# A change to a kernel

A Trainium2 kernel in raw Bass. Each change is traced through the code before it is run; then its result is given, and at the end why.

## The inputs

From the reference program:

~~~python
kernel_name = 'mk_conv_seq_d1_conv_nchw128_1a1f66'
_drawn_inputs = setup_inputs
def setup_inputs(seed: int = 0):
    np.random.seed(seed)
    _w = jnp.asarray
    def _rec_inputs():
        import jax
        import jax.numpy as jnp
        _gk = jax.random.key(seed)
        x = -0.0003957 + 1 * jax.random.normal(jax.random.fold_in(_gk, 1), (32, 128, 56, 56), jnp.float32)
        return x
    x = _rec_inputs()
    def _L0_conv_setup():
        import jax, jax.numpy as jnp
        import numpy as np
        POOL_K = 8
        THRESH = 0.05
        EPS = 1e-05
        def _round_ste(x):
            return x + jax.lax.stop_gradient(jnp.round(x) - x)
        def _quant_act_uint(x, scale, bits):
            n = 2.0 ** bits - 1.0
            return jnp.clip(_round_ste(x / scale), 0.0, n) * scale
        def _quant_weight_per_oc(w, bits):
            n = 2.0 ** (bits - 1) - 1.0
            s = jnp.max(jnp.abs(w), axis=(1, 2, 3), keepdims=True) / n
            return jnp.clip(_round_ste(w / s), -n, n) * s
        def _conv(x, w):
            return jax.lax.conv_general_dilated(x, w, window_strides=(1, 1), padding=((1, 1), (1, 1)), dimension_numbers=('NCHW', 'OIHW', 'NCHW'))
        def _predictor_mask(x):
            B, C, H, W = x.shape
            pooled = x.reshape(B, C, H // POOL_K, POOL_K, W // POOL_K, POOL_K).mean(axis=(3, 5))
            m = pooled >= THRESH
            m = jnp.repeat(jnp.repeat(m, POOL_K, axis=2), POOL_K, axis=3)
            return jax.lax.stop_gradient(m)
        key = jax.random.key(seed)
        k1, k2, k3 = jax.random.split(key, 3)
        x = jax.random.normal(k1, (32, 128, 56, 56), jnp.float32)
        w_high = jax.random.normal(k2, (128, 128, 3, 3), jnp.float32) * 0.05
        w_low = jax.random.normal(k3, (128, 128, 3, 3), jnp.float32) * 0.05
        return {'x': x, 'w_high': w_high, 'w_low': w_low, 'act_scale_high': jnp.float32(0.02), 'act_scale_low': jnp.float32(0.04)}
    _L0_conv_all = _L0_conv_setup()
    _L0_conv_in = {k: v for k, v in _L0_conv_all.items() if k in ('w_high', 'w_low', 'act_scale_high', 'act_scale_low', )}
    del _L0_conv_all
    return {
        "x": x,
        "L0_conv_w_high": _L0_conv_in["w_high"],
        "L0_conv_w_low": _L0_conv_in["w_low"],
        "L0_conv_act_scale_high": _L0_conv_in["act_scale_high"],
        "L0_conv_act_scale_low": _L0_conv_in["act_scale_low"],
    }
def setup_inputs(seed=0):
    import zlib
    import numpy as np
    out = dict(_drawn_inputs(seed))
    spreads = {}
    factors = {}
    for name, (base, spread) in spreads.items():
        noise = np.random.default_rng([zlib.crc32(name.encode()), seed]).standard_normal(out[name].shape)
        drawn = base * np.exp(spread * noise) if base else spread * noise
        out[name] = jnp.asarray(drawn.astype(out[name].dtype))
    for name, factor in factors.items():
        out[name] = (out[name] * factor).astype(out[name].dtype)
    return out
~~~

## The kernel

This version passes the check below. Parts that the changes do not touch are left out, as marked.

~~~python
from contextlib import ExitStack
import concourse.bass as bass
from concourse import mybir
ALU = mybir.AluOpType
ACT = mybir.ActivationFunctionType
AX = mybir.AxisListType
F32 = mybir.dt.float32
F16 = mybir.dt.float16
I16 = mybir.dt.int16
POOL = 8
THRESH = 0.05
EPS = 1e-5
TAPS = 9
BITS = {"h": (8, 8), "l": (4, 4)}
def conv_program(nc, x, w_high, w_low, scales, y):
    B, C, H, W = x.shape
    OC = w_high.shape[0]
    P = 128
    assert C == P and OC == P and H == 56 and W == 56 and B % 2 == 0 and B >= 6
    BY, BX = H // POOL, W // POOL
    HW = H * W
    PITCH = W + 2
    EVEN = (H // 2 + 1) * PITCH + 4
    PLANE = 2 * EVEN
    PAIRS = H // 2
    BAND = ((0, 8), (8, 8), (16, 4), (20, 8))
    BANDS = len(BAND)
    N_MAX = 8 * W
    assert N_MAX <= 512 and sum(count for _, count in BAND) == PAIRS
    SUMS = PAIRS * PITCH + 2
    CUT = (0, 3, BY)
    PART = [(CUT[q], CUT[q + 1]) for q in range(2)]
    FAST = (2, 3)
    FAST_AT = BAND[FAST[0]][0]
    FAST_PAIRS = PAIRS - FAST_AT
    FAST_SUMS = FAST_PAIRS * PITCH + 2
    MATS = TAPS + 12
    G21, G01, GP, GM = TAPS, TAPS + 3, TAPS + 6, TAPS + 9
    FIRST_MATS = TAPS + 6
    BORDERS = 8
    TILES = 3
    xd = x.rearrange("b c h w -> b c (h w)")
    yd = y.rearrange("b c h w -> b c (h w)")
    with ExitStack() as ctx:
        def sb(name, shape, dt):
            return ctx.enter_context(nc.sbuf_tensor(name, shape, dt))
        def sem(name):
            return ctx.enter_context(nc.semaphore(name))
        psum = ctx.enter_context(nc.psum_tensor("psum", [P, 8, 512], F32))
        BANK = [{"A": 4 * s, "B": 4 * s + 1, "T": 4 * s + 2,
# ... lines 51 to 53 left out
        rounded = {k: [sb(f"rounded_{k}{p}", [P, HW], I16) for p in range(2)] for k in "hl"}
        clipped = {k: sb(f"clipped_{k}", [P, HW], F16) for k in "hl"}
# ... lines 56 to 64 left out
        mask = {k: [sb(f"mask_{k}{p}", [P, BY, W], F16) for p in range(2)] for k in "hl"}
        shared = [sb(f"shared{s}", [P, N_MAX], F32) for s in range(2)]
        middle = {b: sb(f"middle{b}", [P, 2, BAND[b][1] * W], F32) for b in FAST}
        outer_taps = {k: sb(f"outer_taps_{k}", [P, 3, C], F16) for k in "hl"}
        half_taps = {k: sb(f"half_taps_{k}", [P, 3, C], F16) for k in "hl"}
        neg_out_scale = sb("neg_out_scale", [P, 1], F32)
        wraw = {k: sb(f"wraw_{k}", [P, TAPS, C], F32) for k in "hl"}
        wint = sb("wint", [P, TAPS, C], I16)
        wq = {k: sb(f"wq_{k}", [P, MATS, C], F16) for k in "hl"}
        wT = {k: sb(f"wT_{k}", [P, MATS, OC], F16) for k in "hl"}
        ident = sb("ident", [P, P], F16)
        zero = sb("zero", [P, 1], F16)
        warm = sb("warm", [P, 1], F16)
        act_scales_sb = sb("act_scales", [P, 2], F32)
        act_scale = {k: act_scales_sb[:, j:j + 1] for j, k in enumerate("lh")}
        inv_act = {k: sb(f"inv_act_{k}", [P, 1], F32) for k in "hl"}
        eps_int = {k: sb(f"eps_int_{k}", [P, 1], I16) for k in "hl"}
        q_eps = {k: sb(f"q_eps_{k}", [P, 1], F32) for k in "hl"}
        neg_q_eps = {k: sb(f"neg_q_eps_{k}", [P, 1], F32) for k in "hl"}
        w_max = {k: sb(f"w_max_{k}", [P, 1], F32) for k in "hl"}
        w_scale = {k: sb(f"w_scale_{k}", [P, 1], F32) for k in "hl"}
        w_inv = {k: sb(f"w_inv_{k}", [P, 1], F32) for k in "hl"}
        ones = sb("ones", [P, 1], F16)
        one = sb("one", [P, 1], F32)
        out_scale = {k: sb(f"out_scale_{k}", [P, 1], F32) for k in "hl"}
        inv_high = sb("inv_high", [P, 1], F32)
        ratio = sb("ratio", [P, 1], F32)
        eps_sum = {k: sb(f"eps_sum_{k}", [P, 1], F32) for k in "hl"}
        bias_part = {k: sb(f"bias_part_{k}", [P, 1], F32) for k in "hl"}
        bias = sb("bias", [P, 1], F32)
        s_scales = sem("scales_loaded")
        s_w = {k: sem(f"w_loaded_{k}") for k in "hl"}
        s_ident = sem("ident_ready")
        s_chain = {e: sem(f"setup_chain_{e}") for e in ("vector", "gpsimd")}
        s_w_inv = {k: sem(f"w_inv_ready_{k}") for k in "hl"}
        s_act = sem("act_scales_ready")
        s_border = [sem(f"borders_ready{p}") for p in range(2)]
        s_w_sum = {k: sem(f"w_sum_ready_{k}") for k in "hl"}
        s_eps_sum = {k: sem(f"eps_sum_ready_{k}") for k in "hl"}
# ... lines 104 to 106 left out
        s_wq = {k: sem(f"wq_ready_{k}") for k in "hl"}
        s_wt = {k: sem(f"w_transposed_{k}") for k in "hl"}
        s_wT = {k: sem(f"wT_ready_{k}") for k in "hl"}
# ... lines 110 to 113 left out
        s_mask = {k: sem(f"mask_ready_{k}") for k in "hl"}
        s_round = {k: sem(f"rounded_ready_{k}") for k in "hl"}
        s_clip = {k: sem(f"clipped_ready_{k}") for k in "hl"}
        s_plane = {k: sem(f"plane_ready_{k}") for k in "hl"}
        s_outer = sem("outer_differences_ready")
        s_inner = sem("inner_differences_ready")
        s_middle = sem("middle_sums_ready")
        s_neg = sem("neg_out_scale_ready")
        s_taps = {k: sem(f"tap_sums_ready_{k}") for k in "hl"}
        s_rowsum = {k: sem(f"rowsum_ready_{k}") for k in "hl"}
        s_low = sem("low_product")
        s_low_inner = sem("low_inner_products")
        s_scaled = sem("low_scaled")
# ... lines 127 to 131 left out
        block = ctx.enter_context(nc.Block())
        def rows(flat, at, stride, count):
            return bass.AP(flat.tensor, flat.offset + at, [list(flat.ap[0]), [stride, count], [1, W]])
        PRODUCTS = {"T": ((None, 3),), "A": ((0, 0), (2, G21)), "B": ((1, G01), (3, 6)),
                    "M1": ((None, GP),), "M2": (("d1-d2", GM),), "M0": (("d0-d2", 0),), "M3": (("d3-d1", 6),)}
        def moving(k, p, band, row, dx):
            t0, count = BAND[band]
            j = "lh".index(k)
            if row == "d1-d2":
                return rows(inner[p][:, j, :], (t0 - FAST_AT) * PITCH + 1 + dx, PITCH, count)
            if row in ("d0-d2", "d3-d1"):
                return rows(outer[p][:, j, int(row == "d0-d2"), :], (t0 - FAST_AT) * PITCH + 1 + dx, PITCH, count)
            if row is None:
                return rows(rowsum[k][p], t0 * PITCH + 1 + dx, PITCH, count)
            return rows(plane[k][p], (1 - row % 2) * EVEN + (t0 + row // 2) * PITCH + 1 + dx, PITCH, count)
        def columns(band):
            return BAND[band][1] * W
        def fast_index(n, band):
            return len(FAST) * (n - 1) + FAST.index(band)
        def prepared(n, q=1):
            return n + 1 + q
        def first_image(n):
            return isinstance(n, int) and n == 0
        def fast(n, band):
            return band in FAST and not first_image(n)
        def early(n):
            return isinstance(n, int) and n < 2
        def over_images(eng, body):
            body(0, 0, 2)
            body(0, 1, 2)
            with eng.Fori(1, B // 2 - 1) as i:
                body(i, 0, 2)
                body(i, 1, 2)
            body(B // 2 - 1, 0, 1)
            body(B // 2 - 1, 1, 0)
        TURN_BANKS = {"l": (3, 7, 3), "h": (4, 5, 3)}
        TURNS = ((0, 8), (8, FIRST_MATS), (FIRST_MATS, MATS))
        w_sum = {"l": psum[:, 3, 0:1], "h": psum[:, 7, 0:1]}
        def setup_link(eng, name):
            count = [0]
            def link(ins):
                count[0] += 1
                ins.then_inc(s_chain[name], 1)
                eng.wait_ge(s_chain[name], count[0])
            return link
        @block.sync
        def _(sp):
# ... lines 179 to 195 left out
            PARTS = ((0, half), (half, HW))
# ... lines 197 to 220 left out
        def _(pool):
            nc.gpsimd.memset(zero[:, :], 0.0).then_inc(s_ident, 1)
            nc.gpsimd.memset(ones[:, :], 1.0).then_inc(s_ident, 1)
            nc.gpsimd.memset(one[:, :], 1.0).then_inc(s_ident, 1)
            nc.gpsimd.memset(ident[:, :], 0.0).then_inc(s_ident, 1)
            pool.wait_ge(s_ident, 4)
            nc.gpsimd.affine_select(out=ident[:, :], in_=ident[:, :], compare_op=ALU.not_equal, fill=1.0,
                                    base=0, pattern=[[-1, P]], channel_multiplier=1).then_inc(s_ident, 1)
            pool.wait_ge(s_act, 1)
            def borders(p):
                for k in "lh":
# ... lines 232 to 235 left out
                    for part in (flat[:, 0:2], sides, flat[:, last:EVEN + PITCH + 2],
# ... lines 237 to 241 left out
                        nc.gpsimd.tensor_scalar(part, src.to_broadcast(shape), neg_q_eps[k][:, 0:1], 1.0, ALU.add,
                                                ALU.mult).then_inc(s_border[p], 1)
            link = setup_link(pool, "gpsimd")
            borders(0)
            for k in "lh":
                pool.wait_ge(s_w_inv[k], 1)
                nc.gpsimd.tensor_tensor(out_scale[k][:, :], w_scale[k][:, :], act_scale[k], ALU.mult
                                        ).then_inc(s_out_scales, 1)
            borders(1)
            pool.wait_ge(s_out_scales, 2)
            for k in "lh":
                pool.wait_ge(s_eps_sum[k], 1)
                link(nc.gpsimd.tensor_tensor(bias_part[k][:, :], eps_sum[k][:, :], out_scale[k][:, :], ALU.mult))
            nc.gpsimd.tensor_tensor(bias[:, :], bias_part["h"][:, :], bias_part["l"][:, :], ALU.add
                                    ).then_inc(s_bias, 1)
        @block.tensor
        def _(pe):
            pe.wait_ge(s_ident, 5)
            def turn_weights(k, m):
                t0, t1 = TURNS[m]
                bank = psum[:, TURN_BANKS[k][m], :].bitcast(F16)
                for t in range(t0, t1):
                    last = nc.tensor.transpose(bank[:, (t - t0) * OC:(t - t0 + 1) * OC], wq[k][:, t, :], ident[:, :])
                last.then_inc(s_wt[k], 1)
            def sum_weights(k):
                pe.wait_ge(s_wT[k], 2)
                for t in range(TAPS):
                    last = nc.tensor.matmul(w_sum[k], wT[k][:, t, :], ones[:, :], start=(t == 0), stop=(t == TAPS - 1))
                last.then_inc(s_w_sum[k], 1)
            def products(k, p, band, tile):
                out = psum[:, BANK[band % 2][tile], 0:columns(band)]
                parts = [(row, mat + dx, dx) for row, mat in PRODUCTS[tile] for dx in range(3)]
                for j, (row, mat, dx) in enumerate(parts):
                    last = nc.tensor.matmul(out, wT[k][:, mat, :], moving(k, p, band, row, dx),
                                            start=(k == "l" and j == 0), stop=(j == len(parts) - 1),
                                            skip_group_check=True)
                return last
            def wait_prepared(signal, n, band):
                if first_image(n):
                    pe.wait_ge(signal, 1 if band == 0 else 2)
                elif band == 0:
                    pe.wait_ge(signal, prepared(n))
            def low(n, p, band):
                g = BANDS * n + band
                new = not (first_image(n) and band < 2)
                wait_prepared(s_rowsum["l"], n, band)
                if new:
                    pe.wait_ge(s_shared, g - 1)
                if fast(n, band):
                    if early(n):
                        pe.wait_ge(s_wT["l"], 3)
                        pe.wait_ge(s_wT["h"], 3)
                    products("l", p, band, "M1")
                    pe.wait_ge(s_inner, n)
                    products("l", p, band, "M2").then_inc(s_low_inner, 1)
                    pe.wait_ge(s_outer, n)
                    pe.wait_ge(s_out, 2 * g - 2)
                    products("l", p, band, "M0")
                    products("l", p, band, "M3").then_inc(s_low, 1)
                else:
                    products("l", p, band, "T")
                    if new:
                        pe.wait_ge(s_out, 2 * g - 2)
                    products("l", p, band, "A")
                    products("l", p, band, "B").then_inc(s_low, 1)
            def high(n, p, band):
                g = BANDS * n + band
                wait_prepared(s_rowsum["h"], n, band)
                if fast(n, band):
                    pe.wait_ge(s_scaled_inner, fast_index(n, band) + 1)
                    products("h", p, band, "M1").then_inc(s_high, 1)
                    products("h", p, band, "M2")
                    pe.wait_ge(s_scaled, g + 1)
                    products("h", p, band, "M0").then_inc(s_high, 1)
                    products("h", p, band, "M3").then_inc(s_high, 1)
                else:
                    pe.wait_ge(s_scaled, g + 1)
                    for tile in "TAB":
                        products("h", p, band, tile).then_inc(s_high, 1)
            pe.wait_ge(s_wq["l"], 3)
            turn_weights("l", 0)
            turn_weights("l", 1)
            def body(i, p, _):
                n = 2 * i + p
                if early(n):
                    pe.wait_ge(s_border[p], BORDERS)
                for pair in range(BANDS // 2):
                    if first_image(n) and pair == 0:
                        pe.wait_ge(s_wT["l"], 2)
                        low(n, p, 0)
                        pe.wait_ge(s_wq["h"], 3)
                        turn_weights("h", 0)
                        turn_weights("h", 1)
                        sum_weights("l")
                        sum_weights("h")
                        high(n, p, 0)
                        low(n, p, 1)
                        high(n, p, 1)
                    else:
                        low(n, p, 2 * pair)
                        low(n, p, 2 * pair + 1)
                        high(n, p, 2 * pair)
                        high(n, p, 2 * pair + 1)
                    if first_image(n):
                        k = "lh"[pair]
                        pe.wait_ge(s_wq[k], 5)
                        if k == "l":
                            pe.wait_ge(s_eps_sum["l"], 1)
                        else:
                            pe.wait_ge(s_wT["l"], 3)
                        turn_weights(k, 2)
            over_images(pe, body)
        def elements(q):
            if q is None:
                return slice(0, HW)
            return slice(PART[q][0] * POOL * W, PART[q][1] * POOL * W)
        @block.scalar
        def _(act):
            def quantise(k, i, p, q):
                n = 2 * i + p
                if first_image(n):
                    part = elements(q)
                    if q == 0:
                        act.wait_ge(s_x_start, 16)
                    else:
                        act.wait_ge(s_x[p], 16)
                else:
                    part = slice(q * HW // 2, (q + 1) * HW // 2)
                    if q == 0:
                        act.wait_ge(s_x[p], 16 * i + 16)
                        if not early(n):
                            act.wait_ge(s_clip[k], prepared(n - 2))
                nc.scalar.activation(rounded[k][p][:, part], xbuf[p][:, part], ACT.Relu,
                                     scale=inv_act[k][:, 0:1]).then_inc(s_round[k], 1)
            def masks(n, p, q=None):
                a0, a1 = (0, BY) if q is None else PART[q]
                act.wait_ge(s_chosen, prepared(n, 1 if q is None else q))
                for k, sign, offset in (("l", -1.0, one[:, 0:1]), ("h", 1.0, 0.0)):
                    if not early(n):
                        act.wait_ge(s_plane[k], prepared(n - 2))
                    nc.scalar.activation(mask[k][p][:, a0:a1, :].rearrange("p a (b x) -> p (a b) x", x=POOL),
                                         chosen[:, a0 * BX:a1 * BX].unsqueeze(2).to_broadcast([P, (a1 - a0) * BX, POOL]),
                                         ACT.Identity, scale=sign, bias=offset).then_inc(s_mask[k], 1)
            def turned_weights(k, m):
                t0, t1 = TURNS[m]
                act.wait_ge(s_wt[k], m + 1)
                bank = psum[:, TURN_BANKS[k][m], :].bitcast(F16)
                nc.scalar.copy(wT[k][:, t0:t1, :], bank[:, 0:(t1 - t0) * OC].rearrange("p (t o) -> p t o", o=OC)
                               ).then_inc(s_wT[k], 1)
            act.wait_ge(s_ident, 4)
            nc.scalar.activation(warm[:, :], zero[:, :], ACT.Relu)
            act.wait_ge(s_act, 1)
            quantise("l", 0, 0, 0)
            quantise("h", 0, 0, 0)
            masks(0, 0, 0)
            for m in range(2):
                turned_weights("l", m)
            quantise("l", 0, 0, 1)
            quantise("h", 0, 0, 1)
            for m in range(2):
                turned_weights("h", m)
            def scale_banks(bank, count, band):
                banks = psum[:, bank:bank + count, 0:columns(band)]
                return nc.scalar.activation(banks, banks, ACT.Identity, scale=ratio[:, 0:1])
            def low_scaled(n, band):
                g = BANDS * n + band
                first = BANK[band % 2]["A"]
                if first_image(n) and band == 0:
                    act.wait_ge(s_ratio, 1)
                if fast(n, band):
                    act.wait_ge(s_low_inner, fast_index(n, band) + 1)
                    scale_banks(first + 2, 2, band).then_inc(s_scaled_inner, 1)
                    act.wait_ge(s_low, g + 1)
                    scale_banks(first, 2, band).then_inc(s_scaled, 1)
                else:
                    act.wait_ge(s_low, g + 1)
                    scale_banks(first, 3, band).then_inc(s_scaled, 1)
            def shared_tile(n, band):
                g = BANDS * n + band
                if first_image(n) and band == 0:
                    act.wait_ge(s_bias, 1)
                act.wait_ge(s_high, TILES * g + 1)
                nc.scalar.activation(shared[band % 2][:, 0:columns(band)], psum[:, BANK[band % 2]["T"], 0:columns(band)],
                                     ACT.Identity, bias=bias[:, 0:1], scale=out_scale["h"][:, 0:1]
                                     ).then_inc(s_shared, 1)
            def body(i, p, ahead):
                n = 2 * i + p
                if first_image(n):
                    low_scaled(n, 0)
                    for k in "lh":
                        act.wait_ge(s_w_sum[k], 1)
                        nc.scalar.activation(eps_sum[k][:, :], w_sum[k], ACT.Identity, scale=q_eps[k][:, 0:1]
                                             ).then_inc(s_eps_sum[k], 1)
                    masks(0, 0, 1)
                    shared_tile(n, 0)
                    quantise("l", 0, 1, 0)
                    quantise("l", 0, 1, 1)
                    low_scaled(n, 1)
                    quantise("h", 0, 1, 0)
                    shared_tile(n, 1)
                    quantise("h", 0, 1, 1)
                    turned_weights("l", 2)
                    masks(1, 1)
                    for q in range(2):
                        quantise("l", 1, 0, q)
                    low_scaled(n, 2)
                    low_scaled(n, 3)
                    shared_tile(n, 2)
                    shared_tile(n, 3)
                    for q in range(2):
                        quantise("h", 1, 0, q)
                    turned_weights("h", 2)
                    return
                if ahead > 0:
                    masks(n + 1, 1 - p)
                if ahead > 1:
                    quantise("l", i + 1, p, 0)
                low_scaled(n, 0)
                if ahead > 1:
                    quantise("l", i + 1, p, 1)
                low_scaled(n, 1)
                shared_tile(n, 0)
                if ahead > 1:
                    quantise("h", i + 1, p, 0)
                shared_tile(n, 1)
                if ahead > 1:
                    quantise("h", i + 1, p, 1)
                low_scaled(n, 2)
                low_scaled(n, 3)
                shared_tile(n, 2)
                shared_tile(n, 3)
            over_images(act, body)
        @block.vector
        def _(dve):
            link = setup_link(dve, "vector")
            def act_scales():
                dve.wait_ge(s_scales, 16)
                for k in "lh":
                    top = 2.0 ** BITS[k][0] - 1.0
# ... lines 481 to 486 left out
                    else:
                        last.then_inc(s_act, 1)
            def weights(k):
                dve.wait_ge(s_w[k], 16)
                link(nc.vector.tensor_reduce(w_max[k][:, :], wraw[k][:, :, :].rearrange("p t c -> p (t c)"), AX.X,
                                             ALU.max, apply_absolute_value=True))
                link(nc.vector.tensor_scalar(w_scale[k][:, :], w_max[k][:, :], 1.0 / (2.0 ** (BITS[k][1] - 1) - 1.0),
                                             None, ALU.mult))
                nc.vector.reciprocal(w_inv[k][:, :], w_scale[k][:, :]).then_inc(s_w_inv[k], 1)
                dve.wait_ge(s_w_inv[k], 1)
                top = 2.0 ** (BITS[k][1] - 1) - 1.0
                link(nc.vector.tensor_scalar(wint[:, :, :], wraw[k][:, :, :], w_inv[k][:, 0:1], None, ALU.mult))
                nc.vector.tensor_scalar(wq[k][:, 0:TAPS, :], wint[:, :, :], top, -top,
                                        ALU.min, ALU.max).then_inc(s_wq[k], 1)
                dve.wait_ge(s_wq[k], 1)
                for at, of in ((G21, 6), (G01, 0)):
                    nc.vector.tensor_tensor(wq[k][:, at:at + 3, :], wq[k][:, of:of + 3, :], wq[k][:, 3:6, :],
                                            ALU.subtract).then_inc(s_wq[k], 1)
            def fast_weights(k):
                dve.wait_ge(s_wq[k], 1)
                nc.vector.tensor_tensor(outer_taps[k][:, :, :], wq[k][:, 0:3, :], wq[k][:, 6:9, :], ALU.add
                                        ).then_inc(s_taps[k], 1)
                nc.vector.tensor_scalar(half_taps[k][:, :, :], wq[k][:, 3:6, :], 0.5, None, ALU.mult
                                        ).then_inc(s_taps[k], 1)
                dve.wait_ge(s_taps[k], 2)
                for at, op in ((GP, ALU.add), (GM, ALU.subtract)):
                    nc.vector.scalar_tensor_tensor(wq[k][:, at:at + 3, :], outer_taps[k][:, :, :], 0.5,
                                                   half_taps[k][:, :, :], ALU.mult, op).then_inc(s_wq[k], 1)
            def low_ratio():
                dve.wait_ge(s_out_scales, 2)
                link(nc.vector.reciprocal(inv_high[:, :], out_scale["h"][:, :]))
                nc.vector.tensor_tensor(ratio[:, :], out_scale["l"][:, :], inv_high[:, :], ALU.mult
                                        ).then_inc(s_ratio, 1)
                nc.vector.tensor_scalar(neg_out_scale[:, :], out_scale["h"][:, :], -1.0, None, ALU.mult
                                        ).then_inc(s_neg, 1)
            def pool_blocks(i, p, q=None):
                n = 2 * i + p
                a0, a1 = (0, BY) if q is None else PART[q]
                if first_image(n) and q == 0:
                    dve.wait_ge(s_x_start, 16)
                else:
                    dve.wait_ge(s_x[p], 16 * i + 16)
                nc.vector.tensor_reduce(
                    pooled[:, a0 * BX:a1 * BX].rearrange("p (a b) -> p a b", b=BX),
                    xbuf[p][:, elements(q)].rearrange("p (a y b x) -> p a b y x", y=POOL, b=BX, x=POOL),
                    AX.XY, ALU.add).then_inc(s_pooled, 1)
            def choose(n, q=None):
                a0, a1 = (0, BY) if q is None else PART[q]
                dve.wait_ge(s_pooled, prepared(n, 1 if q is None else q))
                if not first_image(n):
                    for k in "hl":
                        dve.wait_ge(s_mask[k], prepared(n - 1))
                nc.vector.tensor_scalar(chosen[:, a0 * BX:a1 * BX], pooled[:, a0 * BX:a1 * BX], 1.0 / POOL ** 2, THRESH,
                                        ALU.mult, ALU.is_ge).then_inc(s_chosen, 1)
            def clip(k, n, p, q=None):
                dve.wait_ge(s_round[k], 2 * n + 2 if q is None else q + 1)
                nc.vector.tensor_scalar(clipped[k][:, elements(q)], rounded[k][p][:, elements(q)],
                                        2.0 ** BITS[k][0] - 1.0, q_eps[k][:, 0:1], ALU.min, ALU.subtract
                                        ).then_inc(s_clip[k], 1)
            def apply_mask(k, n, p, q=None):
                a0, a1 = (0, BY) if q is None else PART[q]
                dve.wait_ge(s_clip[k], prepared(n, 1 if q is None else q))
                dve.wait_ge(s_mask[k], prepared(n, 1 if q is None else q))
                if not early(n):
                    dve.wait_ge(s_high, TILES * BANDS * (n - 1))
                flat = plane[k][p]
                to = bass.AP(flat.tensor, flat.offset + a0 * POOL // 2 * PITCH + 2,
                             [list(flat.ap[0]), [PITCH, (a1 - a0) * POOL // 2], [EVEN + PITCH, 2], [1, W]])
                nc.vector.tensor_tensor(
                    to, clipped[k][:, elements(q)].rearrange("p (r s w) -> p r s w", s=2, w=W),
                    mask[k][p][:, a0:a1, :].unsqueeze(2).to_broadcast([P, a1 - a0, POOL, W]),
                    ALU.mult).then_inc(s_plane[k], 1)
            def row_sums(k, n, p, q=None):
                a0, a1 = (0, BY) if q is None else PART[q]
                at, size = a0 * POOL // 2 * PITCH, (a1 - a0) * POOL // 2 * PITCH + 2
                if early(n):
                    dve.wait_ge(s_border[p], BORDERS)
                dve.wait_ge(s_plane[k], prepared(n, 1 if q is None else q))
                flat = plane[k][p]
                nc.vector.tensor_tensor(rowsum[k][p][:, at:at + size], flat[:, at:at + size],
                                        flat[:, EVEN + PITCH + at:EVEN + PITCH + at + size], ALU.add
                                        ).then_inc(s_rowsum[k], 1)
            def inner_differences(n, p):
                at = FAST_AT * PITCH
                for k in "lh":
                    dve.wait_ge(s_plane[k], prepared(n))
                nc.vector.tensor_tensor(inner[p][:, :, :], planes[p][:, :, at:at + FAST_SUMS],
                                        planes[p][:, :, EVEN + PITCH + at:EVEN + PITCH + at + FAST_SUMS],
                                        ALU.subtract).then_inc(s_inner, 1)
            def outer_differences(n, p):
                at = FAST_AT * PITCH
                for k in "lh":
                    dve.wait_ge(s_plane[k], prepared(n))
                def pick(first, second):
                    both = planes[p][:, :, :]
                    return bass.AP(both.tensor, both.offset + at + first,
                                   [list(both.ap[0]), list(both.ap[1]), [second - first, 2], [1, FAST_SUMS]])
                nc.vector.tensor_tensor(outer[p][:, :, :, :], pick(PITCH, EVEN), pick(0, EVEN + PITCH), ALU.subtract
                                        ).then_inc(s_outer, 1)
# ... lines 586 to 590 left out
            def by_rows(flat):
                return flat.rearrange("p (t w) -> p t w", w=W)
            def out_rows(n, p, band):
                g = BANDS * n + band
                common = [shared[band % 2][:, 0:columns(band)] for _ in range(2)]
                dve.wait_ge(s_shared, g + 1)
                if fast(n, band):
                    f = fast_index(n, band)
                    dve.wait_ge(s_high, TILES * g + 2)
                    for e, scale in enumerate((neg_out_scale, out_scale["h"])):
                        nc.vector.scalar_tensor_tensor(middle[band][:, e, :], tile(band, "M2"), scale[:, 0:1],
                                                       common[e], ALU.mult, ALU.add).then_inc(s_middle, 1)
                    common = [middle[band][:, e, :] for e in range(2)]
                for e in range(2):
                    dve.wait_ge(s_high, TILES * g + 2 + e)
                    if fast(n, band):
                        dve.wait_ge(s_middle, 2 * f + 1 + e)
                    nc.vector.scalar_tensor_tensor(y_rows(p, band, e), by_rows(tile(band, "AB"[e])),
                                                   out_scale["h"][:, 0:1], by_rows(common[e]), ALU.mult, ALU.add
                                                   ).then_inc(s_out, 1)
# ... lines 611 to 615 left out
            apply_mask("l", 0, 0, 0)
            row_sums("l", 0, 0, 0)
            weights("h")
            clip("h", 0, 0, 0)
            apply_mask("h", 0, 0, 0)
            row_sums("h", 0, 0, 0)
            low_ratio()
            pool_blocks(0, 0, 1)
            choose(0, 1)
            for k in "lh":
# ... lines 626 to 629 left out
            def body(i, p, ahead):
                n = 2 * i + p
                m, mp = n + 1, 1 - p
                if first_image(n):
                    pool_blocks(0, 1)
                    out_rows(n, p, 0)
                    choose(1)
                    clip("l", m, mp)
                    clip("h", m, mp)
                    out_rows(n, p, 1)
                    for k in "lh":
                        fast_weights(k)
                    pool_blocks(1, 0)
                    choose(2)
                    apply_mask("l", m, mp)
                    row_sums("l", m, mp)
                    out_rows(n, p, 2)
                    apply_mask("h", m, mp)
                    row_sums("h", m, mp)
                    out_rows(n, p, 3)
                    inner_differences(m, mp)
                    outer_differences(m, mp)
                    return
                if ahead > 0:
                    clip("l", m, mp)
                    clip("h", m, mp)
                    apply_mask("l", m, mp)
                    apply_mask("h", m, mp)
                    row_sums("l", m, mp)
                if not early(n):
                    dve.wait_ge(s_stored[p], 32 * i)
                out_rows(n, p, 0)
                if ahead > 0:
                    row_sums("h", m, mp)
                    inner_differences(m, mp)
                out_rows(n, p, 1)
                if ahead > 0:
                    outer_differences(m, mp)
                if ahead > 1:
                    pool_blocks(i + 1, p)
                    choose(n + 2)
                out_rows(n, p, 2)
                out_rows(n, p, 3)
            over_images(dve, body)
def kernel(x, L0_conv_w_high, L0_conv_w_low, L0_conv_act_scale_high, L0_conv_act_scale_low):
# ... lines 675 to 679 left out
    for name, a in (("x", x), ("w_high", L0_conv_w_high), ("w_low", L0_conv_w_low),
                    ("scales", np.tile(np.stack([L0_conv_act_scale_low, L0_conv_act_scale_high]), (128, 1)))):
# ... lines 682 to 685 left out
        args.append(nc.dram_tensor(name, a.shape, mybir.dt.from_np(a.dtype), kind="ExternalInput").ap())
    b, _, h, w = arrays["x"].shape
    y = nc.dram_tensor("y", (b, arrays["w_high"].shape[0], h, w), F32, kind="ExternalOutput").ap()
# ... lines 689 to 692 left out
~~~

## The check

Each version is built for the chip and then run in the instruction-level simulator with its race detector on. The run must end, and the outputs must be finite and agree with the reference within bounds. A version can fail by a data race, a semaphore race, a deadlock, NaN or inf, wrong values, a read of memory that it has not written, or a refusal by the build. The simulator fills memory that was never written with NaN and refuses most reads of bytes that still belong to an earlier tile.

## Change 1, to the kernel above

~~~diff
--- before.py
+++ after.py
@@ -30,13 +30,13 @@
     SUMS = PAIRS * PITCH + 2
     CUT = (0, 3, BY)
     PART = [(CUT[q], CUT[q + 1]) for q in range(2)]
-    FAST = (2, 3)
+    FAST = (3,)
     FAST_AT = BAND[FAST[0]][0]
     FAST_PAIRS = PAIRS - FAST_AT
     FAST_SUMS = FAST_PAIRS * PITCH + 2
-    MATS = TAPS + 12
-    G21, G01, GP, GM = TAPS, TAPS + 3, TAPS + 6, TAPS + 9
-    FIRST_MATS = TAPS + 6
+    G1, G0, G21, G01, G2, GP, GM = range(0, 21, 3)
+    MATS = 21
+    FIRST_MATS = 15
     BORDERS = 8
     TILES = 3
     xd = x.rearrange("b c h w -> b c (h w)")
@@ -65,14 +65,12 @@
         mask = {k: [sb(f"mask_{k}{p}", [P, BY, W], F16) for p in range(2)] for k in "hl"}
         shared = [sb(f"shared{s}", [P, N_MAX], F32) for s in range(2)]
         middle = {b: sb(f"middle{b}", [P, 2, BAND[b][1] * W], F32) for b in FAST}
-        outer_taps = {k: sb(f"outer_taps_{k}", [P, 3, C], F16) for k in "hl"}
-        half_taps = {k: sb(f"half_taps_{k}", [P, 3, C], F16) for k in "hl"}
         neg_out_scale = sb("neg_out_scale", [P, 1], F32)
         wraw = {k: sb(f"wraw_{k}", [P, TAPS, C], F32) for k in "hl"}
         wint = sb("wint", [P, TAPS, C], I16)
-        wq = {k: sb(f"wq_{k}", [P, MATS, C], F16) for k in "hl"}
+        wq = {k: sb(f"wq_{k}", [P, TAPS, C], F16) for k in "hl"}
         wT = {k: sb(f"wT_{k}", [P, MATS, OC], F16) for k in "hl"}
-        ident = sb("ident", [P, P], F16)
+        ident = {v: sb(f"ident{j}", [P, P], F16) for j, v in enumerate((1.0, -1.0, 0.5, -0.5))}
         zero = sb("zero", [P, 1], F16)
         warm = sb("warm", [P, 1], F16)
         act_scales_sb = sb("act_scales", [P, 2], F32)
@@ -119,7 +117,6 @@
         s_inner = sem("inner_differences_ready")
         s_middle = sem("middle_sums_ready")
         s_neg = sem("neg_out_scale_ready")
-        s_taps = {k: sem(f"tap_sums_ready_{k}") for k in "hl"}
         s_rowsum = {k: sem(f"rowsum_ready_{k}") for k in "hl"}
         s_low = sem("low_product")
         s_low_inner = sem("low_inner_products")
@@ -132,8 +129,8 @@
         block = ctx.enter_context(nc.Block())
         def rows(flat, at, stride, count):
             return bass.AP(flat.tensor, flat.offset + at, [list(flat.ap[0]), [stride, count], [1, W]])
-        PRODUCTS = {"T": ((None, 3),), "A": ((0, 0), (2, G21)), "B": ((1, G01), (3, 6)),
-                    "M1": ((None, GP),), "M2": (("d1-d2", GM),), "M0": (("d0-d2", 0),), "M3": (("d3-d1", 6),)}
+        PRODUCTS = {"T": ((None, G1),), "A": ((0, G0), (2, G21)), "B": ((1, G01), (3, G2)),
+                    "M1": ((None, GP),), "M2": (("d1-d2", GM),), "M0": (("d0-d2", G0),), "M3": (("d3-d1", G2),)}
         def moving(k, p, band, row, dx):
             t0, count = BAND[band]
             j = "lh".index(k)
@@ -164,9 +161,24 @@
                 body(i, 1, 2)
             body(B // 2 - 1, 0, 1)
             body(B // 2 - 1, 1, 0)
-        TURN_BANKS = {"l": (3, 7, 3), "h": (4, 5, 3)}
-        TURNS = ((0, 8), (8, FIRST_MATS), (FIRST_MATS, MATS))
-        w_sum = {"l": psum[:, 3, 0:1], "h": psum[:, 7, 0:1]}
+        SUMMED = {}
+        for dx in range(3):
+            SUMMED[G1 + dx] = ((3 + dx, 1.0),)
+            SUMMED[G0 + dx] = ((dx, 1.0),)
+            SUMMED[G2 + dx] = ((6 + dx, 1.0),)
+            SUMMED[G21 + dx] = ((6 + dx, 1.0), (3 + dx, -1.0))
+            SUMMED[G01 + dx] = ((dx, 1.0), (3 + dx, -1.0))
+            SUMMED[GP + dx] = ((dx, 0.5), (3 + dx, 0.5), (6 + dx, 0.5))
+            SUMMED[GM + dx] = ((dx, 0.5), (3 + dx, -0.5), (6 + dx, 0.5))
+        TURNS = ((0, G01), (G01, FIRST_MATS), (FIRST_MATS, MATS))
+        PER_BANK = 4
+        MIDDLE_BANKS = {"l": (1, 3), "h": (3, 7)}
+        w_sum = {k: psum[:, 3, 500 + j:501 + j] for j, k in enumerate("lh")}
+        def turned(k, t):
+            if t < FIRST_MATS:
+                return psum[:, 4 + t // PER_BANK, t % PER_BANK * OC:(t % PER_BANK + 1) * OC]
+            at = (t - FIRST_MATS) % 3 * OC
+            return psum[:, MIDDLE_BANKS[k][(t - FIRST_MATS) // 3], at:at + OC]
         def setup_link(eng, name):
             count = [0]
             def link(ins):
@@ -222,10 +234,12 @@
             nc.gpsimd.memset(zero[:, :], 0.0).then_inc(s_ident, 1)
             nc.gpsimd.memset(ones[:, :], 1.0).then_inc(s_ident, 1)
             nc.gpsimd.memset(one[:, :], 1.0).then_inc(s_ident, 1)
-            nc.gpsimd.memset(ident[:, :], 0.0).then_inc(s_ident, 1)
-            pool.wait_ge(s_ident, 4)
-            nc.gpsimd.affine_select(out=ident[:, :], in_=ident[:, :], compare_op=ALU.not_equal, fill=1.0,
-                                    base=0, pattern=[[-1, P]], channel_multiplier=1).then_inc(s_ident, 1)
+            for v in ident:
+                nc.gpsimd.memset(ident[v][:, :], 0.0).then_inc(s_ident, 1)
+            pool.wait_ge(s_ident, 7)
+            for v in ident:
+                nc.gpsimd.affine_select(out=ident[v][:, :], in_=ident[v][:, :], compare_op=ALU.not_equal, fill=v,
+                                        base=0, pattern=[[-1, P]], channel_multiplier=1).then_inc(s_ident, 1)
             pool.wait_ge(s_act, 1)
             def borders(p):
                 for k in "lh":
@@ -256,17 +270,19 @@
                                     ).then_inc(s_bias, 1)
         @block.tensor
         def _(pe):
-            pe.wait_ge(s_ident, 5)
+            pe.wait_ge(s_ident, 11)
             def turn_weights(k, m):
-                t0, t1 = TURNS[m]
-                bank = psum[:, TURN_BANKS[k][m], :].bitcast(F16)
-                for t in range(t0, t1):
-                    last = nc.tensor.transpose(bank[:, (t - t0) * OC:(t - t0 + 1) * OC], wq[k][:, t, :], ident[:, :])
+                for t in range(*TURNS[m]):
+                    parts = SUMMED[t]
+                    for j, (tap, factor) in enumerate(parts):
+                        last = nc.tensor.matmul(turned(k, t), wq[k][:, tap, :], ident[factor][:, :],
+                                                start=(j == 0), stop=(j == len(parts) - 1))
                 last.then_inc(s_wt[k], 1)
             def sum_weights(k):
                 pe.wait_ge(s_wT[k], 2)
-                for t in range(TAPS):
-                    last = nc.tensor.matmul(w_sum[k], wT[k][:, t, :], ones[:, :], start=(t == 0), stop=(t == TAPS - 1))
+                taps = [g + dx for g in (G0, G1, G2) for dx in range(3)]
+                for j, t in enumerate(taps):
+                    last = nc.tensor.matmul(w_sum[k], wT[k][:, t, :], ones[:, :], start=(j == 0), stop=(j == TAPS - 1))
                 last.then_inc(s_w_sum[k], 1)
             def products(k, p, band, tile):
                 out = psum[:, BANK[band % 2][tile], 0:columns(band)]
@@ -303,6 +319,8 @@
                     if new:
                         pe.wait_ge(s_out, 2 * g - 2)
                     products("l", p, band, "A")
+                    if first_image(n) and band == 0:
+                        pe.wait_ge(s_wT["l"], 3)
                     products("l", p, band, "B").then_inc(s_low, 1)
             def high(n, p, band):
                 g = BANDS * n + band
@@ -317,39 +335,38 @@
                 else:
                     pe.wait_ge(s_scaled, g + 1)
                     for tile in "TAB":
+                        if first_image(n) and band == 0 and tile != "A":
+                            pe.wait_ge(s_wT["h"], 1 if tile == "T" else 2)
                         products("h", p, band, tile).then_inc(s_high, 1)
-            pe.wait_ge(s_wq["l"], 3)
-            turn_weights("l", 0)
-            turn_weights("l", 1)
+            pe.wait_ge(s_wq["l"], 1)
+            for m in range(3):
+                turn_weights("l", m)
             def body(i, p, _):
                 n = 2 * i + p
                 if early(n):
                     pe.wait_ge(s_border[p], BORDERS)
+                if first_image(n):
+                    pe.wait_ge(s_wT["l"], 1)
+                    low(n, p, 0)
+                    pe.wait_ge(s_wq["h"], 1)
+                    turn_weights("h", 0)
+                    turn_weights("h", 1)
+                    sum_weights("l")
+                    high(n, p, 0)
+                    sum_weights("h")
+                    turn_weights("h", 2)
+                    low(n, p, 1)
+                    low(n, p, 2)
+                    high(n, p, 1)
+                    low(n, p, 3)
+                    high(n, p, 2)
+                    high(n, p, 3)
+                    return
                 for pair in range(BANDS // 2):
-                    if first_image(n) and pair == 0:
-                        pe.wait_ge(s_wT["l"], 2)
-                        low(n, p, 0)
-                        pe.wait_ge(s_wq["h"], 3)
-                        turn_weights("h", 0)
-                        turn_weights("h", 1)
-                        sum_weights("l")
-                        sum_weights("h")
-                        high(n, p, 0)
-                        low(n, p, 1)
-                        high(n, p, 1)
-                    else:
-                        low(n, p, 2 * pair)
-                        low(n, p, 2 * pair + 1)
-                        high(n, p, 2 * pair)
-                        high(n, p, 2 * pair + 1)
-                    if first_image(n):
-                        k = "lh"[pair]
-                        pe.wait_ge(s_wq[k], 5)
-                        if k == "l":
-                            pe.wait_ge(s_eps_sum["l"], 1)
-                        else:
-                            pe.wait_ge(s_wT["l"], 3)
-                        turn_weights(k, 2)
+                    low(n, p, 2 * pair)
+                    low(n, p, 2 * pair + 1)
+                    high(n, p, 2 * pair)
+                    high(n, p, 2 * pair + 1)
             over_images(pe, body)
         def elements(q):
             if q is None:
@@ -385,21 +402,25 @@
             def turned_weights(k, m):
                 t0, t1 = TURNS[m]
                 act.wait_ge(s_wt[k], m + 1)
-                bank = psum[:, TURN_BANKS[k][m], :].bitcast(F16)
-                nc.scalar.copy(wT[k][:, t0:t1, :], bank[:, 0:(t1 - t0) * OC].rearrange("p (t o) -> p t o", o=OC)
-                               ).then_inc(s_wT[k], 1)
-            act.wait_ge(s_ident, 4)
+                if m < 2:
+                    made = psum[:, 4:8, :].rearrange("p b n -> p (b n)")[:, t0 * OC:t1 * OC]
+                    to = wT[k][:, t0:t1, :].rearrange("p t o -> p (t o)")
+                else:
+                    b0, b1 = MIDDLE_BANKS[k]
+                    made = psum[:, b0:b1 + 1:b1 - b0, 0:3 * OC]
+                    to = wT[k][:, t0:t1, :].rearrange("p (s t) o -> p s (t o)", s=2)
+                nc.scalar.copy(to, made).then_inc(s_wT[k], 1)
+            act.wait_ge(s_ident, 3)
             nc.scalar.activation(warm[:, :], zero[:, :], ACT.Relu)
             act.wait_ge(s_act, 1)
             quantise("l", 0, 0, 0)
             quantise("h", 0, 0, 0)
+            turned_weights("l", 0)
             masks(0, 0, 0)
-            for m in range(2):
-                turned_weights("l", m)
+            turned_weights("l", 1)
+            turned_weights("l", 2)
             quantise("l", 0, 0, 1)
             quantise("h", 0, 0, 1)
-            for m in range(2):
-                turned_weights("h", m)
             def scale_banks(bank, count, band):
                 banks = psum[:, bank:bank + count, 0:columns(band)]
                 return nc.scalar.activation(banks, banks, ACT.Identity, scale=ratio[:, 0:1])
@@ -426,31 +447,49 @@
                                      ).then_inc(s_shared, 1)
             def body(i, p, ahead):
                 n = 2 * i + p
+                def eps_weights(k):
+                    act.wait_ge(s_w_sum[k], 1)
+                    nc.scalar.activation(eps_sum[k][:, :], w_sum[k], ACT.Identity, scale=q_eps[k][:, 0:1]
+                                         ).then_inc(s_eps_sum[k], 1)
                 if first_image(n):
                     low_scaled(n, 0)
-                    for k in "lh":
-                        act.wait_ge(s_w_sum[k], 1)
-                        nc.scalar.activation(eps_sum[k][:, :], w_sum[k], ACT.Identity, scale=q_eps[k][:, 0:1]
-                                             ).then_inc(s_eps_sum[k], 1)
+                    turned_weights("h", 0)
+                    turned_weights("h", 1)
+                    eps_weights("l")
                     masks(0, 0, 1)
+                    eps_weights("h")
+                    quantise("l", 0, 1, 0)
                     shared_tile(n, 0)
-                    quantise("l", 0, 1, 0)
                     quantise("l", 0, 1, 1)
                     low_scaled(n, 1)
-                    quantise("h", 0, 1, 0)
+                    low_scaled(n, 2)
                     shared_tile(n, 1)
-                    quantise("h", 0, 1, 1)
-                    turned_weights("l", 2)
                     masks(1, 1)
                     for q in range(2):
-                        quantise("l", 1, 0, q)
-                    low_scaled(n, 2)
+                        quantise("h", 0, 1, q)
                     low_scaled(n, 3)
                     shared_tile(n, 2)
                     shared_tile(n, 3)
                     for q in range(2):
-                        quantise("h", 1, 0, q)
+                        quantise("l", 1, 0, q)
                     turned_weights("h", 2)
+                    return
+                if early(n):
+                    low_scaled(n, 0)
+                    quantise("h", 1, 0, 0)
+                    low_scaled(n, 1)
+                    quantise("h", 1, 0, 1)
+                    shared_tile(n, 0)
+                    masks(2, 0)
+                    shared_tile(n, 1)
+                    quantise("l", 1, 1, 0)
+                    low_scaled(n, 2)
+                    quantise("l", 1, 1, 1)
+                    low_scaled(n, 3)
+                    shared_tile(n, 2)
+                    shared_tile(n, 3)
+                    for q in range(2):
+                        quantise("h", 1, 1, q)
                     return
                 if ahead > 0:
                     masks(n + 1, 1 - p)
@@ -498,20 +537,6 @@
                 link(nc.vector.tensor_scalar(wint[:, :, :], wraw[k][:, :, :], w_inv[k][:, 0:1], None, ALU.mult))
                 nc.vector.tensor_scalar(wq[k][:, 0:TAPS, :], wint[:, :, :], top, -top,
                                         ALU.min, ALU.max).then_inc(s_wq[k], 1)
-                dve.wait_ge(s_wq[k], 1)
-                for at, of in ((G21, 6), (G01, 0)):
-                    nc.vector.tensor_tensor(wq[k][:, at:at + 3, :], wq[k][:, of:of + 3, :], wq[k][:, 3:6, :],
-                                            ALU.subtract).then_inc(s_wq[k], 1)
-            def fast_weights(k):
-                dve.wait_ge(s_wq[k], 1)
-                nc.vector.tensor_tensor(outer_taps[k][:, :, :], wq[k][:, 0:3, :], wq[k][:, 6:9, :], ALU.add
-                                        ).then_inc(s_taps[k], 1)
-                nc.vector.tensor_scalar(half_taps[k][:, :, :], wq[k][:, 3:6, :], 0.5, None, ALU.mult
-                                        ).then_inc(s_taps[k], 1)
-                dve.wait_ge(s_taps[k], 2)
-                for at, op in ((GP, ALU.add), (GM, ALU.subtract)):
-                    nc.vector.scalar_tensor_tensor(wq[k][:, at:at + 3, :], outer_taps[k][:, :, :], 0.5,
-                                                   half_taps[k][:, :, :], ALU.mult, op).then_inc(s_wq[k], 1)
             def low_ratio():
                 dve.wait_ge(s_out_scales, 2)
                 link(nc.vector.reciprocal(inv_high[:, :], out_scale["h"][:, :]))
@@ -616,10 +641,10 @@
             apply_mask("l", 0, 0, 0)
             row_sums("l", 0, 0, 0)
             weights("h")
+            low_ratio()
             clip("h", 0, 0, 0)
             apply_mask("h", 0, 0, 0)
             row_sums("h", 0, 0, 0)
-            low_ratio()
             pool_blocks(0, 0, 1)
             choose(0, 1)
             for k in "lh":
@@ -631,24 +656,38 @@
                 n = 2 * i + p
                 m, mp = n + 1, 1 - p
                 if first_image(n):
+                    out_rows(n, p, 0)
                     pool_blocks(0, 1)
-                    out_rows(n, p, 0)
                     choose(1)
+                    out_rows(n, p, 1)
                     clip("l", m, mp)
-                    clip("h", m, mp)
-                    out_rows(n, p, 1)
-                    for k in "lh":
-                        fast_weights(k)
-                    pool_blocks(1, 0)
-                    choose(2)
                     apply_mask("l", m, mp)
                     row_sums("l", m, mp)
+                    clip("h", m, mp)
                     out_rows(n, p, 2)
                     apply_mask("h", m, mp)
                     row_sums("h", m, mp)
                     out_rows(n, p, 3)
+                    return
+                if early(n):
+                    pool_blocks(1, 0)
+                    choose(2)
+                    inner_differences(n, p)
+                    outer_differences(n, p)
+                    clip("l", m, mp)
+                    clip("h", m, mp)
+                    out_rows(n, p, 0)
+                    apply_mask("l", m, mp)
+                    out_rows(n, p, 1)
+                    apply_mask("h", m, mp)
+                    for k in "lh":
+                        row_sums(k, m, mp)
                     inner_differences(m, mp)
                     outer_differences(m, mp)
+                    out_rows(n, p, 2)
+                    pool_blocks(1, 1)
+                    choose(3)
+                    out_rows(n, p, 3)
                     return
                 if ahead > 0:
                     clip("l", m, mp)
~~~

### Trace

1. The diff in order.
- `FAST = (3,)`: FAST_AT 20, FAST_SUMS 466. Matrices are renumbered G1=0, G0=3, G21=6, G01=9, G2=12, GP=15, GM=18.
- `outer_taps`, `half_taps` and `s_taps` go. `wq` shrinks to 9 taps. `ident` becomes four matrices.
- PRODUCTS uses the new names.
- `SUMMED`, `TURNS` (0–9, 9–15, 15–21), `turned` (banks 4–7, four matrices each; middles in banks 1,3 or 3,7). `w_sum` is bank 3, columns 500 and 501.
- GpSimd: four memsets and four selects. `s_ident` targets are 7, 11, and 3 on ScalarE.
- TensorE: transposes become matmuls; `low` and `high` gain `s_wT` waits; the image-0 order is rewritten.
- ScalarE: copies from the new banks; new image-0 and image-1 bodies.
- VectorE: weight differences removed, `low_ratio` moved up, new image-0 and image-1 bodies.

2. Identities. Three constant memsets, then four memsets, give 7. `pool.wait_ge(s_ident, 7)` precedes four selects, giving 11, which `pe.wait_ge(s_ident, 11)` needs. ScalarE's wait for 3 covers `zero`, `ones` and `one`, the first three issued. GpSimd cores may run ahead of each other, but an instruction completes only when all eight are done, and each core takes instructions in order, so count 3 means those three. Closed.

3. Arithmetic. `wq.T @ ident[v]` gives v times the transpose, summed in fp32. GP and GM are multiples of 0.5 below 191, exact in fp16. Each destination closes its group before the next one's `start` clears the bank's bits, and the clear leaves data. A reads G0 and G21, B reads G01 and G2, T reads G1, with the right signs. The values hold.

4. Copies. `psum[:, 4:8, :]` flattened at t*128 matches `turned`, since four matrices fill 512 columns. The slice `1:4:2` gives banks 1,3 and `3:8:4` gives 3,7, six matrices in GP, GM order. Shapes are [P,2,384] on both sides. ScalarE may read fp32 PSUM and write fp16 SBUF. SBUF use falls: three new identities are 768 bytes, while shorter `wq` and the removed taps save more.

5. Image 0 weights. `low(0)` waits `s_wT["l"]` 1 for T and A (matrices 0–8) and 3 before B, which covers 9–14 and also frees bank 1 from GP. Turn h 0 and 1 rewrite banks 4–7 after that same wait. `high(0)` waits 1 before T and 2 before B. `low(1)` writes banks 4–6 after `sum_weights("h")` waited `s_wT["h"]` 2. By bytes each reuse is ordered.

6. Does image 0 deadlock? PE: low0, turns, high0, low1, low2, high1, low3, high2, high3. low2 (g=2) needs s_shared 1 and s_out 2; low3 needs 2 and 4. ScalarE gives shared 0 before low_scaled 1 and 2, then shared 1, then low_scaled 3. VectorE runs out_rows 0, choose(1), out_rows 1 in time for low3. `low_ratio` needs s_out_scales 2; both w_inv come from VectorE beforehand. `s_bias` needs both eps sums, and ScalarE makes both before `shared_tile(0)`. No cycle.

7. Image 1. ScalarE's `quantise("h", 1, 0, 1)` sits after low_scaled 1, whose PE work needs s_shared 4 and s_out 8, all from image 0. VectorE's `clip("h", 2)` therefore gets s_round 6. choose(2) needs s_mask 3, given by masks(1,1); masks(2,0) needs s_chosen 4, already issued. choose(3) needs s_mask 4. Band 3 (g=7) needs s_inner 1, s_outer 1, s_out 12, all issued before out_rows 2. n=2 then finds s_chosen 5 ready. Round counts stay in image order for both k. The bodies of `load_after`, `step` and `store` are left out; printed waits need image 2 and 3 loads no earlier than before.

8. Middle and last trips. For n=2, f=1: s_low_inner 2, s_middle 3 and 4, s_inner 2; the last image omits ahead work. `wait_prepared` agrees with the counts. Closed.

9. Do engines now share a bank without order? The first turn ends at t=8, `psum[:, 4 + t // PER_BANK, ...]` = bank 6, columns 0–127. Its last matmul raises s_wt["l"] to 1, and ScalarE's `turned_weights("l", 0)` reads banks 4, 5 and bank 6 columns 0–127. PE goes straight on with t=9, 10, 11, which are bank 6, columns 128–511, on all partitions. Nothing makes PE wait for that copy; the loop `for m in range(3): turn_weights("l", m)` has no wait. The same recurs for h, between turn 0's copy and turn 1.
The Trainium skill's PSUM page says a TensorE write and a ScalarE read in one bank and quadrant at the same time collide, disjoint columns included, and that the guard is by bank. The removed layout put each turn in its own bank.

10. Would timing part them there? The copy reads 1024 elements before bank 6, about 850 ns at one per cycle, while t=9–11 are six 128-column matmuls, about 640 ns cold. The exact reads may miss, though the instructions overlap and no order exists.

11. Bank 3. `sum_weights("h")` writes column 501 and raises s_w_sum["h"]; the next PE instructions are `turn_weights("h", 2)`, whose t=15–17 write bank 3 columns 0–383 with no wait. ScalarE's `eps_weights("h")` waits only s_w_sum["h"] 1, then reads bank 3 column 501. When ScalarE is already waiting, its short read falls inside those nine matmuls. Bytes differ, so values survive a byte view; the bank does not. The removed code waited `s_eps_sum["l"]` before reusing bank 3 and kept the two w_sum values in banks 3 and 7. Likewise `eps_weights("l")` reading column 500 is not ordered against `sum_weights("h")`.

12. Weighing. Values, counts and progress close. The found fault is unordered TensorE-write and ScalarE-read pairs in bank 6 (both k) and bank 3. They are unordered on every schedule; actual overlap is likely in bank 3. The remaining doubt is that every pair touches disjoint columns, so a check that compares bytes only would let it through. The forecast is a race reported as a PSUM bank conflict, bank 6 during the l turns being met first.

Verdict before the run: it fails with a data race (chance of passing: 45 in 100).

### Result

The version failed with a data race.

~~~text
PsumBankConflict: PSUM bank conflict (core 0): Activation READ(psum) and the earlier PE WRITE(psum) both use PSUM bank 6, partitions 0-31, and nothing orders them: the earlier instruction is PE instruction #18 and engine Activation is only synchronized with PE instructions through #12.
Prior Instruction I-253 :  PE Matmult out=[dt.float32@psum_set+3456:[[4096, 128], [1, 128]]] in=[dt.float16@ident1_set:[[128, 128], [1, 128]], dt.float16@wq_l_set+640:[[1152, 128], [1, 128]]] start_tensor_calc=False stop_tensor_calc=True tile_size=(128, 128) tile_position=(0, 0) 
Current Instruction I-1215 : ACT TensorCopy wait:S[w_transposed_l]>=1 out=[dt.float16@wT_l_set:[[2688, 128], [1, 1152]]] in=[dt.float32@psum_set+2048:[[4096, 128], [1, 1152]]]  update:S[wT_ready_l]++1
~~~

## Trying a fix

Step 9 found this: PE #18 is the last matmul of t=11, `psum+3456` in bank 6, while I-1215 copies t=0–8 knowing PE only through #12. Turns need separate banks. Step 11's bank 3 pairs are the same slip; only waits on `s_eps_sum` order them.

~~~diff
--- before.py
+++ after.py
@@ -162,4 +162,5 @@
             body(B // 2 - 1, 0, 1)
             body(B // 2 - 1, 1, 0)
+        PER_BANK = 4
         SUMMED = {}
         for dx in range(3):
@@ -171,6 +172,5 @@
             SUMMED[GP + dx] = ((dx, 0.5), (3 + dx, 0.5), (6 + dx, 0.5))
             SUMMED[GM + dx] = ((dx, 0.5), (3 + dx, -0.5), (6 + dx, 0.5))
-        TURNS = ((0, G01), (G01, FIRST_MATS), (FIRST_MATS, MATS))
-        PER_BANK = 4
+        TURNS = ((0, 2 * PER_BANK), (2 * PER_BANK, FIRST_MATS), (FIRST_MATS, MATS))
         MIDDLE_BANKS = {"l": (1, 3), "h": (3, 7)}
         w_sum = {k: psum[:, 3, 500 + j:501 + j] for j, k in enumerate("lh")}
@@ -336,5 +336,5 @@
                     pe.wait_ge(s_scaled, g + 1)
                     for tile in "TAB":
-                        if first_image(n) and band == 0 and tile != "A":
+                        if first_image(n) and band == 0:
                             pe.wait_ge(s_wT["h"], 1 if tile == "T" else 2)
                         products("h", p, band, tile).then_inc(s_high, 1)
@@ -347,5 +347,5 @@
                     pe.wait_ge(s_border[p], BORDERS)
                 if first_image(n):
-                    pe.wait_ge(s_wT["l"], 1)
+                    pe.wait_ge(s_wT["l"], 2)
                     low(n, p, 0)
                     pe.wait_ge(s_wq["h"], 1)
@@ -354,5 +354,7 @@
                     sum_weights("l")
                     high(n, p, 0)
+                    pe.wait_ge(s_eps_sum["l"], 1)
                     sum_weights("h")
+                    pe.wait_ge(s_eps_sum["h"], 1)
                     turn_weights("h", 2)
                     low(n, p, 1)
~~~

Turn 0 now fills banks 4 and 5, turn 1 banks 6 and 7. Matrix 8 moves to turn 1, so A waits for 2 copies of either kind. Both sums are read before bank 3 is rewritten. ScalarE reaches both reads without needing the delayed matmuls, so no cycle appears. The remaining risk is a hidden fault in the new image bodies, the left-out loads, or the check's view of the strided bank copies. Chance of passing: 80 in 100.

The patched version passed the check.

The run confirms the patch as a whole, in the simulator and not on a chip; it cures the bank 6 sharing. The bank 3 waits were not tested alone. Given up: l's T in image 0 now waits for a second copy it does not read, and PE waits for two sum reads. "Turns need separate banks": a wait for the copy would serve too. "only waits": another bank for `w_sum["h"]` would part `sum_weights("h")` from the l read. "without needing the delayed matmuls": the h read needs `sum_weights("h")`, which the first new wait delays; no cycle arises because the l read, which that wait counts, does not need it.

## Why change 1 failed

Two engines in one bank need an order even at disjoint columns; the Trainium skill's PSUM page gives this for a TensorE write and a ScalarE read in one quadrant. Before, `TURN_BANKS` gave consecutive turns of one kind different banks, and a wait on `s_eps_sum["l"]` guarded l's reuse of bank 3.

On a chip, whether the two meet in time is not run and unclear: the copy reaches bank 6 only after 1024 elements, and may start late.

The trace in hindsight. The forecast was right, and step 9 decided it.

Step 9 is false in "put each turn in its own bank": the removed `TURN_BANKS` gave l (3, 7, 3), so turns 0 and 2 shared bank 3, guarded by `s_eps_sum["l"]`.

Step 10's "the instructions overlap" is a guess: ScalarE runs two `quantise` calls before that copy, so PE may finish first.

Step 12's doubt about a check that compares bytes only is settled: the message goes by bank.

Step 11's fault is real in the code, but no run reported it. The patched version orders both of its pairs with waits on `s_eps_sum`. Step 7 left the loads and stores open.

To carry over. When PSUM staging is repacked and copied out in groups, check that no later TensorE write enters a bank, in a 32-partition quadrant that an earlier copy or other read by another engine uses, before that read is waited for; disjoint columns do not help.
